# A change to a kernel

A Trainium2 kernel in Tile for eight cores. Each change is traced through the code before it is run; then its result is given, and at the end why.

## The inputs

From the reference program:

~~~python
kernel_name = 'mk_vit_tower_cls_d1_tok_img768_r4_f1ec3d'
~~~

The reference program's inputs, by name, type and shape, before any split over the cores:

~~~text
x: bfloat16 [64, 3, 96, 96]
cls_tok: bfloat16 [1, 1, 192]
L0_tok_W: bfloat16 [192, 768]
L0_tok_b: bfloat16 [192]
L0_attn_qkv_w: bfloat16 [576, 192]
L0_attn_qkv_b: bfloat16 [576]
L0_attn_ln_g: bfloat16 [192]
L0_attn_ln_b: bfloat16 [192]
L0_ffn_f_know: bfloat16 [128, 192, 128]
L0_ffn_r_know: bfloat16 [128, 128, 192]
L0_ffn_W_fk: bfloat16 [192, 64]
L0_ffn_b_fk: bfloat16 [64]
L0_ffn_W_rk: bfloat16 [192, 64]
L0_ffn_b_rk: bfloat16 [64]
L0_ffn_emb_fk: bfloat16 [128, 64]
L0_ffn_emb_rk: bfloat16 [128, 64]
~~~

## The kernel

This version passes the check below. Lines that stand in the diff are not repeated here, as marked.

~~~python
from contextlib import ExitStack
import ml_dtypes
import numpy as np
import concourse.bass as bass
from concourse import mybir
BF = mybir.dt.bfloat16
F32 = mybir.dt.float32
U16 = mybir.dt.uint16
U32 = mybir.dt.uint32
ACT = mybir.ActivationFunctionType
ALU = mybir.AluOpType
AX = mybir.AxisListType
NG = 9
SKEW = 1
TILES = ((0, 3), (3, 3), (6, 2))
def input_shard_spec():
    return {"x": (("core_a", "core_b", "hbm"), None, None, None)}
def _tables():
    c = np.arange(128)
    ident = np.eye(128, dtype=np.float32)
    pack = np.zeros((128, 32), np.float32)
    pack[c, (127 - c) // 4] = 16.0 ** ((127 - c) % 2)
    mask3 = np.zeros((128, 3), np.float32)
    for h in range(3):
        mask3[37 * h:37 * h + 37, h] = 1.0
    ind = np.zeros((128, 111), np.float32)
    n = np.arange(111) % 37
    ind[0] = n != 0
    ind[1] = n == 0
    c15 = np.broadcast_to(15.0 * np.arange(NG), (128, NG))
    half = np.stack([((127 - c) % 4) < 2, ((127 - c) % 4) >= 2], 1).astype(np.float32)
# ... lines 32 to 48 stand in the diff
        cst = st.enter_context(tc.sbuf_pool(name="cst", bufs=1))
# ... lines 50 to 62 stand in the diff
        gb = cst.tile([96, 2, 2], BF, name="gb")
        wr = cst.tile([96, 2, 2, 64], BF, name="wr")
        emb = cst.tile([128, 2, 64], BF, name="emb")
        qb = cst.tile([97, 576], BF, name="qb")
        wrT = cst.tile([64, 2, 193], BF, name="wrT")
        sel = cst.tile([72, NG * 128], BF, name="sel")
        xrows = x.rearrange("b c (hp py) w -> (b c hp) (py w)", py=16)
        xs = [shp.tile([18 * ni, 1536], BF, name=f"x{t}", offset=3072 * t) for t, (b0, ni) in enumerate(TILES)]
# ... lines 71 to 113 stand in the diff
            nc.vector.memset(pT[t][:, :, :, 0:1], 0.0)
            X.append(cst.tile([97, 2, 3, 186], BF, name=f"X{t}"))
# ... lines 116 to 218 stand in the diff
            rs = sm.tile([111, 1], F32, name="rs", tag="rs" + tag)
            nc.vector.bn_stats(bs[0:nt], src)
            nc.vector.bn_aggr(mv[0:nt], bs[0:nt])
            if first:
                nc.scalar.activation(rs[0:nt], mv[0:nt, 1:2], ACT.Ln, bias=eps[0:nt, 1:2], scale=1.0 + 1e-5)
            else:
# ... lines 225 to 232 stand in the diff
                xs[t][:].rearrange("p (y w q) -> p y w q", y=16, q=16))
            p = ps([128, 2, 6 * ni, 18], BF)
            for w in range(2):
                for k in range(6):
                    nc.tensor.transpose(
                        p[:, w, ni * k:ni * k + ni, :].rearrange("p b c -> p (b c)"),
# ... lines 239 to 244 stand in the diff
            nc.tensor.matmul(p[0:nt], lhsT=ind[0:2, 0:nt], rhs=bc[:], start=False, stop=True)
            hT[t] = h = wk.tile([111, 192], F32, name="h", bufs=3)
            nc.scalar.copy(h[0:nt], p[0:nt])
        def s2(t, ni, nt):
            h = hT[t]
            mv, rs = ln_stats(h[0:nt], nt, "a", True)
            xn = wk.tile([111, 192], BF, name="xn")
            nc.vector.tensor_scalar(xn[0:nt], h[0:nt], mv[0:nt, 0:1], rs[0:nt], op0=ALU.subtract, op1=ALU.mult)
            p = ps([96, 2, 112], BF)
            for c in range(2):
                nc.tensor.transpose(p[:, c, 0:nt], xn[0:nt, 96 * c:96 * c + 96], ident[0:nt, 0:nt])
            for c in range(2):
                dst = X[t][0:96, c, 0:ni, 74:111]
                src = p[:, c, 0:nt].rearrange("p (b n) -> p b n", n=37)
                if c:
                    nc.scalar.activation(dst, src, ACT.Identity, bias=gbf[:, 1, c:c + 1], scale=gbf[:, 0, c:c + 1])
                else:
                    nc.vector.tensor_scalar(dst, src, gbf[:, 0, c:c + 1], gbf[:, 1, c:c + 1], op0=ALU.mult, op1=ALU.add)
# ... lines 263 to 269 stand in the diff
                    n = 0
                    for b, src in ((0, X[t]), (1, TX[t])):
                        for c in range(2):
                            kk = 96 + c
                            rhs = src[0:kk, c, 0:ni, 74:111] if b == 0 else src[0:kk, c, 0:ni, :]
                            nc.tensor.matmul(
                                p[:, hg, 0:nt],
                                lhsT=wqk[a][b][0:kk, c, 4 * hg:4 * hg + 4].rearrange("p h s d -> p (h s d)"),
                                rhs=rhs, start=(n == 0), stop=(n == 3))
                            n += 1
                if a == 0:
                    q = Qm[t][:]
                    dst = bass.AP(q.tensor, q.offset, [q.ap[0], [334, 3], [148, ni], [1, 37]])
# ... lines 283 to 298 stand in the diff
            nc.vector.tensor_tensor(D[0:nt], Sv, mx[0:nt].unsqueeze(3).to_broadcast([nt, 4, 3, 37]), op=ALU.subtract)
            PP[t] = P = wk.tile([111, 4, 111], BF, name="P")
            nc.scalar.activation(P[0:nt].rearrange("p r n -> p (r n)"), D[0:nt].rearrange("p r g k -> p (r g k)"), ACT.Exp)
        def s4v(t, ni, nt):
            for i in range(ni):
                p = ps([111, 4, 3, 16])
                for g in range(3):
                    for c in range(2):
                        kk = 96 + c
                        nc.tensor.matmul(
                            p[:, :, g, :], lhsT=X[t][0:kk, c, i, 74 - 37 * g:185 - 37 * g],
                            rhs=wv[0:kk, c, :, g, :], start=(c == 0), stop=(c == 1))
                (nc.vector.tensor_copy if i == 1 else nc.scalar.copy)(V[t][:, i, :, 0:48], p[:].rearrange("p r g d -> p r (g d)"))
        def s5(t, ni, nt):
            P, h = PP[t], hT[t]
            p = ps([111, 4, 112], BF)
            for r in range(4):
                nc.tensor.transpose(p[:, r, 0:nt], P[0:nt, r, :], ident[0:nt, 0:nt])
            q = PT[t][:]
            dst = bass.AP(q.tensor, q.offset, [q.ap[0], [333, 4], [148, ni], [1, 37]])
            (nc.scalar.copy if t == 1 else nc.vector.tensor_copy)(dst, p[:, :, 0:nt].rearrange("p r (i n) -> p r i n", n=37))
            U = ps([111, 4, 51])
            for r in range(4):
                for i in range(ni):
                    nc.tensor.matmul(U[0:nt, r, :], lhsT=PT[t][:, 333 * r + 111 * i:333 * r + 111 * i + nt], rhs=V[t][:, i, r, :], start=(i == 0), stop=(i == ni - 1))
            rc = sm.tile([111, 4, 3], F32, name="rc")
            nc.vector.reciprocal(rc[0:nt], U[0:nt, :, 48:51])
            h1T[t] = h1 = wk.tile([111, 192], F32, name="h1", bufs=3)
            hv = h1[0:nt].rearrange("p (g r d) -> p r g d", g=3, r=4)
            nc.vector.tensor_tensor(hv, U[0:nt, :, 0:48].rearrange("p r (g d) -> p r g d", g=3),
                                    rc[0:nt].unsqueeze(3).to_broadcast([nt, 4, 3, 16]), op=ALU.mult)
            nc.vector.tensor_add(h1[0:nt], h1[0:nt], h[0:nt])
        def s6(t, ni, nt):
            h1 = h1T[t]
            mv, rs = ln_stats(h1[0:nt], nt, "b", False)
            x2S[t] = x2 = wk.tile([111, 192], BF, name="x2")
            x2v = x2[0:nt].rearrange("p (j d) -> p j d", j=6)
            nc.vector.tensor_scalar(x2v, h1[0:nt].rearrange("p (d j) -> p j d", j=6), mv[0:nt, 0:1], rs[0:nt], op0=ALU.subtract, op1=ALU.mult)
            p = ps([96, 2, 112], BF)
            for c in range(2):
                nc.tensor.transpose(p[:, c, 0:nt], x2[0:nt, 96 * c:96 * c + 96], ident[0:nt, 0:nt])
            nc.scalar.copy(x2T[t][0:96, :, 0:nt], p[:, :, 0:nt])
            LT[t] = L = ps([111, 2, 128])
            for c in range(2):
                kk = 96 + c
                nc.tensor.matmul(L[0:nt].rearrange("p s n -> p (s n)"), lhsT=x2T[t][0:kk, c, 0:nt], rhs=mr[0:kk, c, :], start=(c == 0), stop=(c == 1))
        def s7(t, ni, nt):
            L, x2 = LT[t], x2S[t]
            x2v = x2[0:nt].rearrange("p (j d) -> p j d", j=6)
            m8 = sm.tile([111, 2, 8], F32, name="m8")
            i8 = sm.tile([111, 2, 8], U32, name="i8")
            ng = sm.tile([111, 2], F32, name="ng")
            exT[t] = ex = sm.tile([111, 2, 4], F32, name="ex")
            es = sm.tile([111, 2], F32, name="es")
            zs = sm.tile([111, 2], F32, name="zs")
            ej = wk.tile([111, 128], BF, name="ej")
            for s in range(2):
                nc.vector.max(m8[0:nt, s, :], L[0:nt, s, :])
            nc.gpsimd.tensor_scalar_mul(ng[0:nt], m8[0:nt, :, 0], -1.0)
# ... lines 358 to 385 stand in the diff
            for s in range(2):
                p = ps([128, NG, 32])
                for g in range(NG):
                    nc.tensor.matmul(p[:, g, :], lhsT=sel[:, 128 * g:128 * g + 128], rhs=tp[:, s, :], start=True, stop=True)
                if s:
# ... lines 391 to 408 stand in the diff
            for k in range(4):
                nc.vector.tensor_scalar_mul(hw[0:nt, :, k, :], hs[0:nt], ex[0:nt, 1, k:k + 1])
            p = ps([128, 4, 112], BF)
# ... lines 412 to 421 stand in the diff
                for j in range(4):
                    nc.tensor.matmul_sparse(accs[t][:], lhsT=zr[t][:, j, :], tags=tgT[t][:, 1, g, :], rhs=R[:, g, :, j, :],
                                            start=(g == 0 and j == 0), stop=(g == NG - 1 and j == 3))
        for t, (b0, ni) in enumerate(TILES):
            nt = 37 * ni
            nc.vector.scalar_tensor_tensor(mine[0:nt, t, :], accs[t][0:nt], rdT[t][0:nt, 1:2], h1T[t][0:nt], op0=ALU.mult, op1=ALU.add)
        every = shp.tile([128, 8, 3, 192], BF, name="every", offset=0)
        ev = every[:].rearrange("p r t d -> p r (t d)")
        with tc.collective(replica_groups=[list(range(8))], shared_outs=[ev], sems=1) as cc:
            (recv,) = cc.sems
            cc.remote_dma_broadcast_einops(ev, mine[:].rearrange("p t d -> p (t d)"), remote_sem=recv, repeat="R p f -> S p R f")
            cc.wait_inc(recv, 16, acquire=[ev])
        of = out[:, :, :].rearrange("(r b) n d -> r (b n) d", r=8)
        for t, (b0, ni) in enumerate(TILES):
            nt = 37 * ni
            cut = 96 if t < 2 else 64
            for lo, hi in ((0, cut), (cut, nt)):
                nc.sync.dma_start(
                    out=of[:, 37 * b0 + lo:37 * b0 + hi, :].rearrange("r p d -> p r d"),
                    in_=every[lo:hi, :, t, :])
~~~

## The check

Each version is built for the chip and then run in the instruction-level simulator with its race detector on. The run must end, and the outputs must be finite and agree with the reference within bounds. A version can fail by a data race, a semaphore race, a deadlock, NaN or inf, wrong values, a read of memory that it has not written, or a refusal by the build. The simulator fills memory that was never written with NaN and refuses most reads of bytes that still belong to an earlier tile. Tile gives a tile its slot at its first write; tiles of one tag take their slots in the order in which the code first writes them, while other ready work may be reordered; a deadlock over slots is found when the kernel is built.

## Change 1, to the kernel above

~~~diff
--- before.py
+++ after.py
@@ -32,17 +32,18 @@
     sel = np.zeros((128, NG, 4, 32), np.float32)
     for r in range(72):
         sel[r, (r % 36) // 4, r % 4, :] = 256.0 if r >= 36 else 1.0
-    tb = np.concatenate([ident, pack, mask3, ind, c15], axis=1)
     ks = np.where((c % 32) < 16, 0.3, -0.05)[:, None]
-    tf = np.concatenate([ks, mask3, half, np.full((128, 1), 65535.0)], axis=1)
-    return tb.astype(ml_dtypes.bfloat16), np.ascontiguousarray(tf.astype(np.float32)), sel[:72].reshape(72, -1).astype(ml_dtypes.bfloat16)
+    hm = (c[:, None] // 32 == np.arange(4)[None, :]).astype(np.float32)
+    tf = np.concatenate([ks, mask3, half, np.full((128, 1), 65535.0), hm], axis=1)
+    tb = np.concatenate([ident, pack, ind, c15], axis=1).astype(ml_dtypes.bfloat16)
+    tf = np.ascontiguousarray(tf.astype(np.float32)).view(ml_dtypes.bfloat16)
+    return np.concatenate([tb, tf], axis=1), sel[:72].reshape(72, -1).astype(ml_dtypes.bfloat16)
 def kernel(tc, ins, outs):
     nc = tc.nc
     out = outs[0]
-    tb_np, tf_np, sel_np = _tables()
+    tb_np, sel_np = _tables()
     sel_d = nc.inline_tensor(sel_np, name="sel_const")
     tb_d = nc.inline_tensor(tb_np, name="tb_const")
-    tf_d = nc.inline_tensor(tf_np, name="tf_const")
     x = ins["x"]
     f_know, r_know = ins["L0_ffn_f_know"], ins["L0_ffn_r_know"]
     with ExitStack() as st:
@@ -50,13 +51,11 @@
         shp = st.enter_context(tc.sbuf_pool(name="shp", bufs=1))
         wk = st.enter_context(tc.sbuf_pool(name="wk", bufs=2))
         sm = st.enter_context(tc.sbuf_pool(name="sm", bufs=3))
-        pg = st.enter_context(tc.psum_pool(name="pg", bufs=4))
-        psc = st.enter_context(tc.psum_pool(name="psc", bufs=1))
+        pg = st.enter_context(tc.psum_pool(name="pg", bufs=6))
+        psc = st.enter_context(tc.psum_pool(name="psc", bufs=2))
         def ps(shape, dt=F32):
             return pg.tile(shape, dt, name="pst", tag="pst")
-        nc.scalar.preload_act_table_set("natural_log_exp_and_others")
         tb = cst.tile([128, tb_np.shape[1]], BF, name="tb")
-        tf = cst.tile([128, tf_np.shape[1]], F32, name="tf")
         tokw = cst.tile([96, 2, 768], BF, name="tokw")
         qkvw = cst.tile([96, 6, 192], BF, name="qkvw")
         bc = cst.tile([2, 192], BF, name="bc")
@@ -71,43 +70,65 @@
         def load_x(eng, t):
             b0, ni = TILES[t]
             eng.dma_start(out=xs[t][:], in_=xrows[18 * b0:18 * (b0 + ni), :])
-        load_x(nc.sync, 0)
-        nc.scalar.dma_start(out=tb[:], in_=tb_d[:, :])
-        nc.scalar.dma_start(out=tokw[:], in_=ins["L0_tok_W"].rearrange("(a p) d -> p a d", p=96))
-        load_x(nc.sync, 1)
-        nc.sync.dma_start(out=qkvw[:], in_=ins["L0_attn_qkv_w"].rearrange("(a p) d -> p a d", p=96))
-        nc.scalar.dma_start(out=bc[0:1, :], in_=ins["L0_tok_b"].rearrange("(o d) -> o d", o=1))
-        nc.scalar.dma_start(out=bc[1:2, :], in_=ins["cls_tok"].rearrange("a b d -> (a b) d"))
-        nc.sync.dma_start(out=qb[96:97, :], in_=ins["L0_attn_qkv_b"].rearrange("(o d) -> o d", o=1))
-        with nc.allow_non_contiguous_dma(reason="small per-partition vectors"):
-            nc.sync.dma_start(out=gb[:, 0, :], in_=ins["L0_attn_ln_g"].rearrange("(c p) -> p c", p=96))
-            nc.sync.dma_start(out=gb[:, 1, :], in_=ins["L0_attn_ln_b"].rearrange("(c p) -> p c", p=96))
-        nc.sync.dma_start(out=tf[:], in_=tf_d[:, :])
-        load_x(nc.sync, 2)
-        for s, nm in enumerate(("fk", "rk")):
+        def row(v):
+            return v.rearrange("(o d) -> o d", o=1)
+        def router_loads(s, nm):
             nc.sync.dma_start(out=wr[:, :, s, :], in_=ins[f"L0_ffn_W_{nm}"].rearrange("(c p) s -> p c s", p=96))
             nc.sync.dma_start(out=emb[:, s, :], in_=ins[f"L0_ffn_emb_{nm}"][:, :])
             with nc.allow_non_contiguous_dma(reason="small per-partition vectors"):
                 nc.sync.dma_start(out=wrT[:, s, 192:193], in_=ins[f"L0_ffn_b_{nm}"].rearrange("(p o) -> p o", o=1))
-        nc.sync.dma_start(out=sel[:], in_=sel_d[:, :])
+        load_x(nc.sync, 0)
+        nc.scalar.dma_start(out=tb[:], in_=tb_d[:, :])
+        nc.sync.dma_start(out=tokw[:], in_=ins["L0_tok_W"].rearrange("(a p) d -> p a d", p=96))
+        load_x(nc.scalar, 1)
+        nc.scalar.preload_act_table_set("natural_log_exp_and_others")
+        nc.sync.dma_start(out=qkvw[:], in_=ins["L0_attn_qkv_w"].rearrange("(a p) d -> p a d", p=96))
+        nc.sync.dma_start(out=bc[0:1, :], in_=row(ins["L0_tok_b"]))
+        nc.sync.dma_start(out=bc[1:2, :], in_=ins["cls_tok"].rearrange("a b d -> (a b) d"))
+        with nc.allow_non_contiguous_dma(reason="small per-partition vectors"):
+            nc.sync.dma_start(out=gb[:, 0, :], in_=ins["L0_attn_ln_g"].rearrange("(c p) -> p c", p=96))
+            nc.sync.dma_start(out=gb[:, 1, :], in_=ins["L0_attn_ln_b"].rearrange("(c p) -> p c", p=96))
+        nc.sync.dma_start(out=qb[96:97, :], in_=row(ins["L0_attn_qkv_b"]))
+        load_x(nc.sync, 2)
+        F = cst.tile([128, NG, 4, 6, 128], BF, name="F")
+        R = cst.tile([128, NG, 4, 4, 192], BF, name="R")
+        def zero(eng, ap):
+            eng.memset(ap.bitcast(U32), 0)
+        def zero_rows(W):
+            w4 = W[:].rearrange("p g t j r -> p g t (j r)")
+            zero(nc.gpsimd, w4[96:128, 0:8, 3, :])
+            zero(nc.gpsimd, w4[64:128, 8, :, :])
+        def expert_loads(W, src, j, g):
+            if g < 8:
+                for s in range(4):
+                    np_ = 96 if s == 3 else 128
+                    nc.sync.dma_start(
+                        out=W[0:np_, g, s].rearrange("p j r -> p (j r)"),
+                        in_=src[15 * g + 4 * s:15 * g + 4 * s + np_ // 32].rearrange("b (p j) r -> (b p) (j r)", j=j))
+            else:
+                for b in range(2):
+                    nc.sync.dma_start(
+                        out=W[32 * b:32 * b + 32, g].rearrange("p t j r -> p t (j r)"),
+                        in_=src[15 * g + 4 * b:15 * g + 4 * b + 4].rearrange("n (p j) r -> p n (j r)", j=j))
+        zero_rows(F)
+        for g in range(NG):
+            expert_loads(F, f_know, 6, g)
+            if g == 0:
+                router_loads(0, "fk")
+                router_loads(1, "rk")
+                nc.sync.dma_start(out=sel[:], in_=sel_d[:, :])
+        ident = tb[:, 0:128]
+        pack = tb[:, 128:160]
+        ind = tb[:, 160:271]
+        c15 = tb[:, 271:280]
+        tf = tb[:, 280:302].bitcast(F32)
+        ks, hmask, c65535, hm = tf[:, 0:1], tf[:, 4:6], tf[:, 6:7], tf[:, 7:11]
         wqk = [[cst.tile([97, 2, 12, 2, 16], BF, name=f"w{a}{b}") for b in range(2)] for a in range(2)]
         wv = cst.tile([97, 2, 4, 3, 16], BF, name="wv")
-        F = cst.tile([128, NG, 4, 6, 128], BF, name="F")
-        R = cst.tile([128, NG, 4, 4, 192], BF, name="R")
-        for W, src, j in ((F, f_know, 6), (R, r_know, 4)):
-            for g in range(NG):
-                for b in range(4 if g < 8 else 2):
-                    nr = 3 if b == 3 else 4
-                    n0 = 15 * g + 4 * b
-                    nc.sync.dma_start(
-                        out=W[32 * b:32 * b + 32, g, 0:nr].rearrange("p t j r -> p t (j r)"),
-                        in_=src[n0:n0 + nr].rearrange("n (p j) r -> p n (j r)", j=j))
-        def zero(eng, ap):
-            eng.memset(ap.bitcast(U32), 0)
         for a in range(2):
             for b in range(2):
                 zero(nc.gpsimd if a else nc.vector, wqk[a][b][:].rearrange("p c h s d -> p (c h s d)"))
-        pT, X, TX, Qm, PT, V, x2T, zf, zr = [], [], [], [], [], [], [], [], []
+        pT, X, TX, Qm, Kz, PT, V, x2T, zf, zr = ([] for _ in range(10))
         for t, (b0, ni) in enumerate(TILES):
             nt = 37 * ni
             pT.append(cst.tile([128, 6, ni, 37], BF, name=f"pT{t}"))
@@ -116,103 +137,101 @@
             zero(nc.vector if t == 0 else nc.gpsimd, X[t][:].rearrange("p c i n -> p (c i n)"))
             nc.gpsimd.memset(X[t][96:97, 1, :, 74:111], 1.0)
             x2T.append(cst.tile([97, 2, 111], BF, name=f"x2T{t}"))
-            nc.gpsimd.memset(x2T[t][96:97, :, :], 1.0)
+            nc.gpsimd.memset(x2T[t][96:97, 1, :], 1.0)
             if t < 2:
                 TX.append(cst.tile([97, 2, 3, 37], BF, name=f"TX{t}"))
                 Qm.append(cst.tile([128, 3, 334], BF, name=f"Qm{t}"))
                 zero(nc.gpsimd, Qm[t][:].rearrange("p g n -> p (g n)"))
+                Kz.append(cst.tile([128, 3, 3, 4, 37], BF, name=f"Kz{t}"))
                 PT.append(cst.tile([111, 1332], BF, name=f"PT{t}"))
                 zero(nc.gpsimd, PT[t][:])
                 V.append(cst.tile([111, 3, 4, 51], BF, name=f"V{t}"))
+                nc.gpsimd.tensor_copy(
+                    V[t][:, :, :, 48:51].rearrange("p i h k -> p (i h) k"),
+                    tf[0:111, 1:4].unsqueeze(1).to_broadcast([111, 12, 3]))
             zf.append(cst.tile([128, 6, 128], BF, name=f"zf{t}"))
             nc.gpsimd.memset(zf[t][:, :, nt:128], 0.0)
             zr.append(cst.tile([128, 4, 128], BF, name=f"zr{t}"))
             nc.gpsimd.memset(zr[t][:, :, nt:128], 0.0)
-        for t in range(2):
-            nc.gpsimd.tensor_copy(
-                V[t][:, :, :, 48:51].rearrange("p i h k -> p (i h) k"),
-                tf[0:111, 1:4].unsqueeze(1).to_broadcast([111, 12, 3]))
-        for buf in (TX, Qm, PT, V):
+        for buf in (TX, Qm, Kz, PT, V):
             buf.append(buf[0])
         mine = cst.tile([128, 3, 192], BF, name="mine")
         zero(nc.gpsimd, mine[:].rearrange("p t d -> p (t d)"))
-        for W in (F, R):
-            w4 = W[:].rearrange("p g t j r -> p g t (j r)").bitcast(U32)
-            nc.gpsimd.memset(w4[96:128, :, 3, :], 0)
-            nc.gpsimd.memset(w4[64:96, 8, :, :], 0)
-            nc.gpsimd.memset(w4[96:128, 8, 0:3, :], 0)
-        ident = tb[:, 0:128]
-        pack = tb[:, 128:160]
-        m3 = tf[:, 1:4]
-        ind = tb[:, 163:274]
-        c15 = tb[:, 274:283]
-        hmask = tf[:, 4:6]
-        ks = tf[:, 0:1]
-        c65535 = tf[:, 6:7]
+        zero_rows(R)
+        for g in range(NG):
+            expert_loads(R, r_know, 4, g)
         eps = cst.tile([128, 2], F32, name="eps")
         nc.vector.memset(eps[:, 0:1], 1e-5)
         nc.vector.memset(eps[:, 1:2], 1e-10)
         wt = cst.tile([128, 6, 192], BF, name="wt")
-        for half in range(2):
-            p = ps([128, 3, 192], BF)
-            for k in range(3):
-                for a in range(2):
-                    d0 = (3 * half + k) * 128
-                    nc.tensor.transpose(p[:, k, 96 * a:96 * a + 96], tokw[:, a, d0:d0 + 128], ident[0:96, 0:96])
-            (nc.vector.tensor_copy if half else nc.scalar.copy)(wt[:, 3 * half:3 * half + 3, :], p[:])
-        for a in range(2):
+        gbf = cst.tile([96, 2, 2], F32, name="gbf")
+        mr = cst.tile([97, 2, 256], BF, name="mr")
+        def prep_tok():
+            for half in range(2):
+                p = ps([128, 3, 192], BF)
+                for k in range(3):
+                    for a in range(2):
+                        d0 = (3 * half + k) * 128
+                        nc.tensor.transpose(p[:, k, 96 * a:96 * a + 96], tokw[:, a, d0:d0 + 128], ident[0:96, 0:96])
+                (nc.vector.tensor_copy if half else nc.scalar.copy)(wt[:, 3 * half:3 * half + 3, :], p[:])
+        def prep_qkv():
+            for a in range(2):
+                p = ps([96, 2, 192], BF)
+                for c in range(2):
+                    for e in range(2):
+                        nc.tensor.transpose(p[:, c, 96 * e:96 * e + 96], qkvw[:, 2 * a + e, 96 * c:96 * c + 96], ident[0:96, 0:96])
+                src = p[:].rearrange("p c (h d) -> p c h d", h=12)
+                nc.vector.tensor_copy(wqk[a][0][0:96, :, :, 0, :], src)
+                nc.scalar.copy(wqk[a][1][0:96, :, :, 1, :], src)
             p = ps([96, 2, 192], BF)
             for c in range(2):
                 for e in range(2):
-                    nc.tensor.transpose(p[:, c, 96 * e:96 * e + 96], qkvw[:, 2 * a + e, 96 * c:96 * c + 96], ident[0:96, 0:96])
-            src = p[:].rearrange("p c (h d) -> p c h d", h=12)
-            nc.vector.tensor_copy(wqk[a][0][0:96, :, :, 0, :], src)
-            nc.scalar.copy(wqk[a][1][0:96, :, :, 1, :], src)
-        p = ps([96, 2, 192], BF)
-        for c in range(2):
-            for e in range(2):
-                nc.tensor.transpose(p[:, c, 96 * e:96 * e + 96], qkvw[:, 4 + e, 96 * c:96 * c + 96], ident[0:96, 0:96])
-        for c in range(2):
-            nc.vector.tensor_copy(
-                wv[0:96, c].rearrange("p h g d -> p g h d"),
-                p[:, c].rearrange("p (g h d) -> p g h d", g=3, h=4))
-        for a in range(2):
-            for b in range(2):
-                nc.gpsimd.tensor_copy(wqk[a][b][96:97, 1, :, b, :], qb[96:97, 192 * a:192 * a + 192].rearrange("o (h d) -> o h d", h=12))
-        nc.gpsimd.tensor_copy(wv[96:97, 1].rearrange("p h g d -> p g h d"), qb[96:97, 384:576].rearrange("o (g h d) -> o g h d", g=3, h=4))
-        gbf = cst.tile([96, 2, 2], F32, name="gbf")
-        nc.vector.tensor_copy(gbf[:], gb[:])
-        ss = cst.tile([128, 2], F32, name="ss")
-        junk = cst.tile([128, 64], F32, name="junk")
-        embn = cst.tile([128, 2, 64], BF, name="embn")
-        for s in range(2):
-            nc.scalar.activation(junk[:], emb[:, s, :], ACT.Square, accum_out=ss[:, s:s + 1])
-        nc.vector.tensor_scalar_max(ss[:], ss[:], 1e-37)
-        nc.scalar.activation(ss[:], ss[:], ACT.Ln)
-        nc.scalar.activation(ss[:], ss[:], ACT.Exp, scale=0.5)
-        nc.vector.tensor_scalar_add(ss[:], ss[:], 1e-8)
-        nc.vector.reciprocal(ss[:], ss[:])
-        for s in range(2):
-            nc.vector.tensor_scalar_mul(embn[:, s, :], emb[:, s, :], ss[:, s:s + 1])
-        embT = cst.tile([64, 2, 128], BF, name="embT")
-        p = ps([64, 2, 128], BF)
-        for s in range(2):
-            nc.tensor.transpose(p[:, s, :], embn[:, s, :], ident)
-        nc.vector.tensor_copy(embT[:], p[:])
-        p = ps([64, 2, 2, 96], BF)
-        for s in range(2):
-            for c in range(2):
-                nc.tensor.transpose(p[:, s, c, :], wr[:, c, s, :], ident[0:96, 0:96])
-        for s in range(2):
-            nc.vector.tensor_copy(wrT[:, s, 0:192].rearrange("p (j d) -> p j d", j=6),
-                                  p[:, s].rearrange("p c d -> p (c d)").rearrange("p (d j) -> p j d", j=6))
-        mr = cst.tile([97, 2, 256], BF, name="mr")
-        for c in range(2):
-            p = ps([97, 256])
-            kk = 96 + c
-            for s in range(2):
-                nc.tensor.matmul(p[0:kk, 128 * s:128 * s + 128], lhsT=wrT[:, s, 96 * c:96 * c + kk], rhs=embT[:, s, :], start=True, stop=True)
-            nc.vector.tensor_copy(mr[0:kk, c, :], p[0:kk, :])
+                    nc.tensor.transpose(p[:, c, 96 * e:96 * e + 96], qkvw[:, 4 + e, 96 * c:96 * c + 96], ident[0:96, 0:96])
+            for c in range(2):
+                nc.vector.tensor_copy(
+                    wv[0:96, c].rearrange("p h g d -> p g h d"),
+                    p[:, c].rearrange("p (g h d) -> p g h d", g=3, h=4))
+            for a in range(2):
+                for b in range(2):
+                    nc.gpsimd.tensor_copy(wqk[a][b][96:97, 1, :, b, :], qb[96:97, 192 * a:192 * a + 192].rearrange("o (h d) -> o h d", h=12))
+            nc.gpsimd.tensor_copy(wv[96:97, 1].rearrange("p h g d -> p g h d"), qb[96:97, 384:576].rearrange("o (g h d) -> o g h d", g=3, h=4))
+            nc.vector.tensor_copy(gbf[:], gb[:])
+        def prep_router():
+            ss = cst.tile([128, 2], F32, name="ss")
+            junk = cst.tile([128, 64], F32, name="junk")
+            embn = cst.tile([128, 2, 64], BF, name="embn")
+            for s in range(2):
+                nc.scalar.activation(junk[:], emb[:, s, :], ACT.Square, accum_out=ss[:, s:s + 1])
+            nc.vector.tensor_scalar_max(ss[:], ss[:], 1e-37)
+            nc.scalar.activation(ss[:], ss[:], ACT.Ln)
+            nc.scalar.activation(ss[:], ss[:], ACT.Exp, scale=0.5)
+            nc.vector.tensor_scalar_add(ss[:], ss[:], 1e-8)
+            nc.vector.reciprocal(ss[:], ss[:])
+            for s in range(2):
+                nc.vector.tensor_scalar_mul(embn[:, s, :], emb[:, s, :], ss[:, s:s + 1])
+            embT = cst.tile([64, 2, 128], BF, name="embT")
+            p = ps([64, 2, 128], BF)
+            for s in range(2):
+                nc.tensor.transpose(p[:, s, :], embn[:, s, :], ident)
+            for s in range(2):
+                e, q = embT[:, s], p[:, s]
+                nc.vector.tensor_copy(
+                    bass.AP(e.tensor, e.offset, [e.ap[0], [15, 8], [4, 4], [1, 4]]),
+                    bass.AP(q.tensor, q.offset, [q.ap[0], [15, 8], [1, 4], [4, 4]]))
+                nc.vector.tensor_copy(e[:, 120:128], q[:, 120:128])
+            p = ps([64, 2, 2, 96], BF)
+            for s in range(2):
+                for c in range(2):
+                    nc.tensor.transpose(p[:, s, c, :], wr[:, c, s, :], ident[0:96, 0:96])
+            for s in range(2):
+                nc.vector.tensor_copy(wrT[:, s, 0:192].rearrange("p (j d) -> p j d", j=6),
+                                      p[:, s].rearrange("p c d -> p (c d)").rearrange("p (d j) -> p j d", j=6))
+            for c in range(2):
+                p = ps([97, 256])
+                kk = 96 + c
+                for s in range(2):
+                    nc.tensor.matmul(p[0:kk, 128 * s:128 * s + 128], lhsT=wrT[:, s, 96 * c:96 * c + kk], rhs=embT[:, s, :], start=True, stop=True)
+                nc.vector.tensor_copy(mr[0:kk, c, :], p[0:kk, :])
         def ln_stats(src, nt, tag, first):
             bs = sm.tile([111, nc.vector.BN_STATS_DIM], F32, name="bs", tag="bs" + tag)
             mv = sm.tile([111, nc.vector.BN_AGGR_DIM], F32, name="mv", tag="mv" + tag)
@@ -225,8 +244,8 @@
                 nc.scalar.activation(rs[0:nt], mv[0:nt, 1:2], ACT.Ln, bias=eps[0:nt, 0:1])
             nc.scalar.activation(rs[0:nt], rs[0:nt], ACT.Exp, scale=-0.5)
             return mv, rs
-        hT, KT, PP, h1T, x2S, LT, rt, tgT, exT, rdT = ([None] * 3 for _ in range(10))
-        def s1(t, ni, nt):
+        hT, KT, PP, h1T, x2S, LT, rt, tgT, exT, rdT, hpT = ([None] * 3 for _ in range(11))
+        def s1a(t, ni, nt):
             xr = wk.tile([54, 2, 3, 256], BF, name="xr")
             nc.vector.tensor_copy(
                 xr[0:18 * ni].rearrange("p a b (y q) -> p y (a b) q", q=16),
@@ -239,6 +258,7 @@
                         xr[0:18 * ni, w].rearrange("p s q -> p (s q)")[:, 128 * k:128 * k + 128], ident[0:18 * ni, 0:18 * ni])
                 dst = pT[t][:, :, :, 1:37].rearrange("p k b (n w) -> p w (k b) n", w=2)[:, w]
                 (nc.scalar.copy if w else nc.vector.tensor_copy)(dst, p[:, w])
+        def s1b(t, ni, nt):
             p = ps([111, 192])
             for k in range(6):
                 nc.tensor.matmul(p[0:nt], lhsT=pT[t][:, k].rearrange("p b n -> p (b n)"), rhs=wt[:, k, :], start=(k == 0), stop=False)
@@ -263,7 +283,7 @@
             nc.vector.tensor_add(TX[t][:, :, 0:ni, :], X[t][:, :, 0:ni, 73:110], X[t][:, :, 0:ni, 74:111])
             nc.vector.tensor_add(TX[t][:, :, 0:ni, :], TX[t][:, :, 0:ni, :], X[t][:, :, 0:ni, 75:112])
         def s3(t, ni, nt):
-            KT[t] = K = wk.tile([128, 3, 111], BF, name="K")
+            K = wk.tile([128, 3, 111], BF, name="K")
             for a in range(2):
                 p = ps([128, 3, 111])
                 for hg in range(3):
@@ -283,16 +303,17 @@
                     nc.scalar.copy(dst, p[:, :, 0:nt].rearrange("p g (i n) -> p g i n", n=37))
                 else:
                     nc.scalar.mul(K[:, :, 0:nt], p[:, :, 0:nt], ks)
+                    for r in range(4):
+                        nc.vector.tensor_scalar_mul(
+                            Kz[t][:, :, 0:ni, r, :], K[:, :, 0:nt].rearrange("p g (i n) -> p g i n", n=37), hm[:, r:r + 1])
         def s4(t, ni, nt):
-            S = psc.tile([128, 4, 512], F32, name="S")
-            Sv = S[0:nt, :, 0:111].rearrange("p r (g k) -> p r g k", g=3)
+            S = psc.tile([128, 512], F32, name="S")
             for hg in range(3):
                 for i in range(ni):
-                    for r in range(4):
-                        nc.tensor.matmul(
-                            Sv[:, r, hg, :], lhsT=Qm[t][32 * r:32 * r + 32, hg, 111 * i:111 * i + nt],
-                            rhs=KT[t][32 * r:32 * r + 32, hg, 37 * i:37 * i + 37],
-                            start=(i == 0), stop=(i == ni - 1))
+                    nc.tensor.matmul(
+                        S[0:nt, 148 * hg:148 * hg + 148], lhsT=Qm[t][:, hg, 111 * i:111 * i + nt],
+                        rhs=Kz[t][:, hg, i].rearrange("p r n -> p (r n)"), start=(i == 0), stop=(i == ni - 1))
+            Sv = S[0:nt, 0:444].rearrange("p (g r k) -> p r g k", g=3, r=4)
             mx = sm.tile([111, 4, 3], F32, name="mx")
             nc.vector.tensor_reduce(mx[0:nt], Sv, axis=AX.X, op=ALU.max)
             D = wk.tile([111, 4, 3, 37], F32, name="D")
@@ -358,28 +379,18 @@
             for s in range(2):
                 nc.vector.max_index(i8[0:nt, s, :], m8[0:nt, s, :], L[0:nt, s, :])
                 nc.scalar.activation(ex[0:nt, s, :], m8[0:nt, s, 0:4], ACT.Exp, bias=ng[0:nt, s:s + 1], accum_out=es[0:nt, s:s + 1])
-            xw = wk.tile([111, 6, 4, 32], BF, name="xw")
-            for k in range(4):
-                nc.vector.tensor_scalar_mul(xw[0:nt, :, k, :], x2v, ex[0:nt, 0, k:k + 1])
-            p = ps([128, 6, 112], BF)
-            for j in range(6):
-                nc.tensor.transpose(p[:, j, 0:nt], xw[0:nt, j].rearrange("p k d -> p (k d)"), ident[0:nt, 0:nt])
-            nc.scalar.copy(zf[t][:, 0:3, 0:nt], p[:, 0:3, 0:nt])
-            nc.vector.tensor_copy(zf[t][:, 3:6, 0:nt], p[:, 3:6, 0:nt])
             u = sm.tile([111, 2, NG, 4], F32, name="u")
             v = sm.tile([111, 2, NG, 4], F32, name="v")
-            A = sm.tile([111, 2, 2, NG, 4], BF, name="A")
-            i4 = sm.tile([111, 2, 4], F32, name="i4")
-            nc.gpsimd.tensor_copy(i4[0:nt], i8[0:nt, :, 0:4])
-            nc.gpsimd.tensor_tensor(u[0:nt], i4[0:nt].unsqueeze(2).to_broadcast([nt, 2, NG, 4]),
+            A = sm.tile([111, 2, 2, NG * 4], BF, name="A")
+            nc.vector.tensor_tensor(u[0:nt], i8[0:nt, :, 0:4].unsqueeze(2).to_broadcast([nt, 2, NG, 4]),
                                     c15[0:nt].unsqueeze(1).unsqueeze(3).to_broadcast([nt, 2, NG, 4]), op=ALU.subtract)
-            nc.gpsimd.tensor_scalar(v[0:nt], u[0:nt], 15.0, 0.0, op0=ALU.subtract, op1=ALU.min)
+            nc.vector.tensor_scalar(v[0:nt], u[0:nt], 15.0, 0.0, op0=ALU.subtract, op1=ALU.min)
             nc.vector.scalar_tensor_tensor(u[0:nt], u[0:nt], 0.0, v[0:nt], op0=ALU.is_ge, op1=ALU.mult)
-            for hf in range(2):
-                nc.gpsimd.tensor_scalar_mul(A[0:nt, :, hf], u[0:nt], hmask[0:nt, hf:hf + 1])
+            nc.vector.tensor_tensor(A[0:nt], u[0:nt].rearrange("p s g k -> p s (g k)").unsqueeze(2).to_broadcast([nt, 2, 2, NG * 4]),
+                                    hmask[0:nt].unsqueeze(1).unsqueeze(3).to_broadcast([nt, 2, 2, NG * 4]), op=ALU.mult)
             p = ps([72, 2, 32])
             for s in range(2):
-                nc.tensor.matmul(p[:, s, :], lhsT=A[0:nt, s].rearrange("p f g k -> p (f g k)"), rhs=pack[0:nt], start=True, stop=True)
+                nc.tensor.matmul(p[:, s, :], lhsT=A[0:nt, s].rearrange("p f g -> p (f g)"), rhs=pack[0:nt], start=True, stop=True)
             tp = wk.tile([72, 2, 32], BF, name="tp")
             nc.scalar.copy(tp[:], p[:])
             tgT[t] = tg = wk.tile([128, 2, NG, 32], U16, name="tg", bufs=3)
@@ -391,18 +402,32 @@
                     nc.scalar.activation(tg[:, s], p[:], ACT.Identity, bias=c65535)
                 else:
                     nc.vector.tensor_scalar_add(tg[:, s], p[:], 65535.0)
+            xw = wk.tile([111, 6, 4, 32], BF, name="xw")
+            for k in range(4):
+                if k < 2:
+                    nc.vector.tensor_scalar_mul(xw[0:nt, :, k, :], x2v, ex[0:nt, 0, k:k + 1])
+                else:
+                    nc.scalar.mul(xw[0:nt, :, k, :], x2v, ex[0:nt, 0, k:k + 1])
+            p = ps([128, 6, 112], BF)
+            for j in range(6):
+                nc.tensor.transpose(p[:, j, 0:nt], xw[0:nt, j].rearrange("p k d -> p (k d)"), ident[0:nt, 0:nt])
+            nc.scalar.copy(zf[t][:, 0:3, 0:nt], p[:, 0:3, 0:nt])
+            nc.vector.tensor_copy(zf[t][:, 3:6, 0:nt], p[:, 3:6, 0:nt])
             for s in range(2):
                 nc.scalar.activation(ej[0:nt], L[0:nt, s, :], ACT.Exp, bias=ng[0:nt, s:s + 1], accum_out=zs[0:nt, s:s + 1])
             rdT[t] = rd = sm.tile([111, 2], F32, name="rd")
             nc.vector.scalar_tensor_tensor(rd[0:nt], zs[0:nt], 1e-8, es[0:nt], op0=ALU.mult, op1=ALU.add)
             nc.vector.reciprocal(rd[0:nt], rd[0:nt])
-        def s8(t, ni, nt):
-            tg, rd, ex = tgT[t], rdT[t], exT[t]
-            hp = ps([128, 128])
-            for g in range(NG):
+        def s8(t, part):
+            tg = tgT[t]
+            if part == 0:
+                hpT[t] = ps([128, 128])
+            for g in range(3 * part, 3 * part + 3):
                 for j in range(6):
-                    nc.tensor.matmul_sparse(hp[:], lhsT=zf[t][:, j, :], tags=tg[:, 0, g, :], rhs=F[:, g, :, j, :],
+                    nc.tensor.matmul_sparse(hpT[t][:], lhsT=zf[t][:, j, :], tags=tg[:, 0, g, :], rhs=F[:, g, :, j, :],
                                             start=(g == 0 and j == 0), stop=(g == NG - 1 and j == 5))
+        def s9(t, ni, nt):
+            rd, ex, hp = rdT[t], exT[t], hpT[t]
             hs = wk.tile([111, 4, 32], BF, name="hs")
             nc.scalar.mul(hs[0:nt], hp[0:nt].rearrange("p (r j) -> p j r", j=4), rd[0:nt, 0:1])
             hw = wk.tile([111, 4, 4, 32], BF, name="hw")
@@ -412,10 +437,49 @@
             for j in range(4):
                 nc.tensor.transpose(p[:, j, 0:nt], hw[0:nt, j].rearrange("p k r -> p (k r)"), ident[0:nt, 0:nt])
             nc.scalar.copy(zr[t][:, :, 0:nt], p[:, :, 0:nt])
-        stages = (s1, s2, s3, s4, s4v, s5, s6, s7, s8)
-        order = sorted((k + SKEW * t, t, k) for k in range(len(stages)) for t in range(3))
-        for _, t, k in order:
-            stages[k](t, TILES[t][1], 37 * TILES[t][1])
+        def run(stage, t):
+            stage(t, TILES[t][1], 37 * TILES[t][1])
+        prep_tok()
+        run(s1a, 0)
+        run(s1b, 0)
+        prep_qkv()
+        run(s1a, 1)
+        run(s2, 0)
+        run(s1b, 1)
+        run(s1a, 2)
+        run(s3, 0)
+        run(s2, 1)
+        run(s4, 0)
+        run(s1b, 2)
+        run(s4v, 0)
+        run(s3, 1)
+        run(s2, 2)
+        run(s5, 0)
+        run(s4, 1)
+        run(s4v, 1)
+        prep_router()
+        run(s6, 0)
+        run(s3, 2)
+        run(s5, 1)
+        run(s7, 0)
+        run(s4, 2)
+        run(s4v, 2)
+        run(s6, 1)
+        s8(0, 0)
+        run(s5, 2)
+        s8(0, 1)
+        run(s7, 1)
+        s8(0, 2)
+        run(s6, 2)
+        run(s9, 0)
+        s8(1, 0)
+        run(s7, 2)
+        s8(1, 1)
+        s8(1, 2)
+        run(s9, 1)
+        for part in range(3):
+            s8(2, part)
+        run(s9, 2)
         accs = [ps([128, 192]) for t in range(3)]
         for g in range(NG):
             for t in range(3):
~~~

### Trace

1. Diff inventory, in order.
 - `_tables`: the fp32 table is viewed as bf16 and appended to `tb`; `mask3` leaves the bf16 part; a head mask `hm` [128,4] joins.
 - Pools: `pg` goes 4 to 6 bufs, `psc` 1 to 2.
 - Loads: reordered over sync and scalar; expert weights go to a new (block, slot) layout in `F` and `R`; `zero_rows` replaces the old memsets.
 - Constants: new column slices of `tb`; new `Kz` tiles; `V` mask copy moved; `x2T` ones row only for c=1.
 - Preparation becomes `prep_tok`, `prep_qkv`, `prep_router`; `embT` gets a permuted copy.
 - `s1` is split; `s3` writes `Kz`; `s4` uses one bank and 128-row matmuls.
 - `s7`: tag arithmetic moves to VectorE, `xw` work moves later; `s8` is split into three parts plus `s9`; explicit order replaces the sort.

2. Table columns. 128+32+111+9 = 280 bf16 columns; the fp32 part is 1+3+2+1+4 = 11 columns, 22 bf16, total 302. Slices `0:128`, `128:160`, `160:271`, `271:280`, `280:302` match. The byte offset is 560, a multiple of 4, so the `bitcast(F32)` is aligned, as the Trainium skill's SBUF page requires. In `tf`: ks 0, mask3 1:4, half 4:6, 65535 at 6, hm 7:11, and the slices agree. Could a low half of an fp32 look like a bf16 NaN? 65535.0 is 0x477FFF00, low half 0xFF00, exponent 254, finite; 0.3 and -0.05 end in 0x999A and 0xCCCD, finite.

3. Expert layout. Before, partition block b, slot t held expert 15g+4b+t. Now `W[0:np_, g, s]` takes `src[15 * g + 4 * s:...]` with "(b p)", so block b, slot t holds 15g+4t+b. Do the tags still name the right expert? The tags derive from the position in L, and `embT` is permuted: destination 15g+4a+c takes source 15g+a+4c, so position 4b+t carries expert 15g+4t+b. It matches for both `s`, and both `F` and `R` use the same loader.

4. The 16-wide window over stride 15 overlaps. For g=0, a=c=3 writes column 15 from column 15, and g=1, a=c=0 writes 15 from 15: the same value. The last, g=7, reaches column 120 from 120, and the following copy of `120:128` writes it again identically on the same engine. Group 8 loads 4b+t untransposed, agreeing with the unpermuted copy. The bias column of `wrT` is multiplied by `embT` too, so it permutes with it; the softmax sum `zs` does not depend on column order.

5. Uninitialized bytes in `F`/`R`. For g<8, s=3 loads 3 experts into partitions 0:96, and `w4[96:128, 0:8, 3, :]` zeroes the rest. For g=8 DMAs fill 0:64 of all four slots, and `w4[64:128, 8, :, :]` zeroes the rest. The DMA and memset regions are disjoint, so no order is needed. "(b p)" merges: the stride of b is 32 times the stride of p for both 6x128 and 4x192.

6. `x2T` row 96, c=0 is no longer written. Is it read? `lhsT=x2T[t][0:kk, c, 0:nt]` with kk=96 for c=0 stops at row 95; c=1 reads row 96, set to 1. Closed.

7. `s4`. K is [128,3,111]; `Kz[t][:, :, 0:ni, r, :]` gets K times `hm[:, r]`, one 32-row block per r. The 128-row product with `Qm` therefore keeps only head r's rows. The first trip hg=0, i=0 reads `Qm` columns 0:111 and writes S 0:148; hg=2 writes 296:444. S is 2048 bytes, one bank. `start` at hg=1 clears the bank's bits while hg=0 already has its last term, and the data stay; the PSUM page says only bits are cleared. Matmuls complete in program order per the TensorE page. `Sv` regroups 444 columns to (r, g, k), which is the shape of `D`.

8. t=2 borrows buffer 0. `run(s4, 0)` precedes `run(s3, 2)`, so `Qm[0]`, `Kz[0]` are read before being rewritten. For t=2, windows 0:74 and 111:185 see blocks at 0 and 148, so the stale third block at 296 stays outside. `run(s5, 0)` precedes `run(s4v, 2)` and `run(s5, 2)`; `run(s3, 0)` precedes `run(s2, 2)` for `TX`. Tile's access tracking supplies the waits.

9. PSUM space: 6+2 = 8 banks. The largest `pst` tile is `[128, 6, 112]` BF, 1344 bytes. SBUF growth is mainly `Kz`, 2664 bytes twice, minus `tf`. `F` and `R` are 110592 bytes together, and the printed small tiles leave a margin well over 5 KiB under about 208 KiB.

10. Deadlock over six `pst` slots? `hpT[0]` is written at `s8(0, 0)` and held to `s9`. Then come two tiles in `s5(2)`, and four in `s7(1)`: in a strict rotation the fourth would want hp0's slot. hp0's release needs `s8(0, 1)`, `s8(0, 2)` and the `hs` multiply with `rd`, none of which needs a later `pst` tile, and such ready work may be ordered ahead. With a free pool only L1 and hp0 are long-lived, leaving four. L's last readers, the `zs` activations, need only L and `ng`. At the end three `accs` follow `s9(2)`, where no hp or L remains needed. No cycle is visible.

11. SBUF rotation: `ex`, `rd`, `tg`, `h`, `h1` have three slots for three t. P and `x2` have two: s4(0), s5(0), s4(1), s5(1), s4(2) never holds three P, and s7(0) ends before s6(2).

12. `s7` operands. `u` subtracts bf16 `c15` from uint32 `i8` on VectorE; integers are converted to fp32 and are exact below 2^24. The broadcasts agree: [nt,2,9,4], then [nt,2,2,36] from `u` and `hmask`. `A[0:nt, s]` gives 72 columns in (f, g, k) order as before. All of these start at partition 0 in SBUF. `nc.scalar.mul` with an fp32 column as scale is legal.

13. Producers before readers: `prep_tok` before `s1b(0)`; `prep_qkv` (`gbf`, `wqk`, `wv`) before `s2(0)`, `s3(0)`, `s4v(0)`; `prep_router` (`mr`) before `s6(0)`. `V`'s mask copy follows the definition of `tf`. `s8` writes hp only between `start` at g=0 and `stop` at g=8, in its own bank.

14. Weighing. Nothing followed to a failure. The riskiest new access is the transposed expert layout, closed by the `[1, 4], [4, 4]` source pattern for `embT`; next is the slot pressure of `hpT`, closed by its release not needing any later tile. The forecast is a pass, with remaining doubt in the scheduling of PSUM slots and in builder rules not shown.

Verdict before the run: it passes the check (chance of passing: 85 in 100).

### Result

The version was refused by the build.

~~~text
AssertionError: TensorCopy output 0 (embT_638): the access pattern [[256, 64], [15, 8], [4, 4], [1, 4]] ([step, count] pairs, steps in elements) names some elements more than once. No semaphore wait can go between two writes of one instruction, and bass does not define which of them stays (an accumulating DMA loses additions). Name each element once, or split the instruction into several, each waiting for the one before to complete.
~~~

## Trying a fix

Step 4 already found this overlap but took equal values for permission. The refused `[15, 8], [4, 4], [1, 4]` output of `embT` is that 16-wide window at stride 15. A repair can omit the last corner, keep the permutation and write columns 0 to 119 once; the printed `Qm` and `PT` patterns are disjoint.

~~~diff
--- before.py
+++ after.py
@@ -216,7 +216,9 @@
             for s in range(2):
                 e, q = embT[:, s], p[:, s]
-                nc.vector.tensor_copy(
-                    bass.AP(e.tensor, e.offset, [e.ap[0], [15, 8], [4, 4], [1, 4]]),
-                    bass.AP(q.tensor, q.offset, [q.ap[0], [15, 8], [1, 4], [4, 4]]))
+                for a0, na, n in ((0, 3, 4), (3, 1, 3)):
+                    ea, qa = e[:, 4 * a0:128], q[:, a0:128]
+                    nc.vector.tensor_copy(
+                        bass.AP(ea.tensor, ea.offset, [ea.ap[0], [15, 8], [4, na], [1, n]]),
+                        bass.AP(qa.tensor, qa.offset, [qa.ap[0], [15, 8], [1, na], [4, n]]))
                 nc.vector.tensor_copy(e[:, 120:128], q[:, 120:128])
             p = ps([64, 2, 2, 96], BF)
~~~

The first copy fills offsets 0 to 11 of each group of 15, the second 12 to 14 from source offsets 3, 7 and 11. Eight groups give 120 distinct columns, and the existing copy gives the last eight. No tile or byte is added; two more small VectorE copies are. The refusal came at build time, so a later builder rule, a PSUM slot deadlock or a numeric fault may have stayed hidden; a pass is likelier. Chance of passing: 79 in 100.

The patched version was refused by the build.

~~~text
ValueError: Not enough space for pool "sm" with 4.3125 kb per partition, max_allocated=0 in MemoryType.SB. There was 2.65625 kb per partition left
Pool allocated at kernel.py:53
~~~

### A second try, on top of the first

The first fault is gone: the overlap message no longer appears, and SBUF space that it hid now shows. Pool "sm" needs 4.3125 kb per partition and finds 2.65625 kb, so 1.65625 kb, or 1696 bytes, are missing. Step 9 promised a margin. The change set this off with `Kz.append(cst.tile(...))` inside `if t < 2`: 3 * 3 * 4 * 37 bf16 elements are 2664 bytes, taken twice. A repair must free at least 1696 bytes. One `Kz` suffices, because `run(s4, 0)` precedes `run(s3, 1)` and `run(s4, 1)` precedes `run(s3, 2)`: each use is read before the next is written. Shrinking `xr` or the `sm` rotation would also free bytes, but `xr` is written for t=1 early, and `u`, `v` and `A` together leave almost no margin.

~~~diff
--- before.py
+++ after.py
@@ -143,5 +143,5 @@
                 Qm.append(cst.tile([128, 3, 334], BF, name=f"Qm{t}"))
                 zero(nc.gpsimd, Qm[t][:].rearrange("p g n -> p (g n)"))
-                Kz.append(cst.tile([128, 3, 3, 4, 37], BF, name=f"Kz{t}"))
+                Kz.append(Kz[0] if t else cst.tile([128, 3, 3, 4, 37], BF, name="Kz0"))
                 PT.append(cst.tile([111, 1332], BF, name=f"PT{t}"))
                 zero(nc.gpsimd, PT[t][:])
~~~

Freeing 2664 bytes covers the missing 1696 and leaves about 960. Every `s3` rewrites blocks 0 to ni - 1 for all four heads, and `s4` reads only those, so no stale block enters. Tile makes the next `Kz` write wait for the earlier matmuls, which need nothing later, so no cycle arises. PSUM slot scheduling and numeric behaviour of the change remain untested, since both refusals stopped the build first. Chance of passing: 80 in 100.

The patched version passed the check.

The run confirms both patches together, in the simulator and not on a chip. Together they cure both faults. The split copy keeps the permutation. The shared `Kz` gives up one buffer, so the `Kz` writes of `run(s3, 1)` must wait for the matmuls of `run(s4, 0)`, and those of `run(s3, 2)` for `run(s4, 1)`. The split alone did not pass; the shared `Kz` was never run alone.

## Why change 1 failed

The deciding rule comes from the first message: one instruction may name each output element once, and equal values are no exemption. The old dense `nc.vector.tensor_copy(embT[:], p[:])` obeyed it. The second refusal gives the other rule: all SBUF pools open at once must fit together in a partition, with every buffer of each tag counted and tiles that `offset=` puts on the same bytes counted once. Before the change no `Kz` tiles took space.

On a chip. The build refuses this version, so no program exists and nothing reaches a chip.

The trace in hindsight. Step 4 went wrong. It found the fault's exact place, "The 16-wide window over stride 15 overlaps", and closed it with "the same value". The equality holds: the source for a=c=3 is 15g+15, as it is for a=c=0 of the next group. It was assumed, without a rule, that equal values make a repeated output element legal inside one instruction.

The printed counts showed the repeat: eight groups of sixteen make 128 names, while the highest column is 120, so there are 121 elements. The Trainium skill's DMA page states naming each element once for a DMA destination; for a VectorE output the message supplies the rule. Step 4's other overlap, column 120 rewritten by `e[:, 120:128]`, lies between two instructions, which that rule does not forbid.

Step 14 then named this copy's source pattern as what closes the risk, when the same copy's output was what the build refused.

Step 9 was also false: it named `Kz` as the main growth but claimed a margin "well over 5 KiB" without adding a total. The second refusal showed a shortage instead. The first refusal had hidden it, and the patched version needed the shared `Kz` as well as the split copy.

To carry over. When a change writes a tile through a hand-built access pattern, compare the number of names with the number of distinct output elements inside each single instruction. A step smaller than the span of the inner dimensions is a reason to count, not a proof of a repeat: `[1, 4], [4, 4]` interleaves and names sixteen distinct elements, while `[15, 8]` over a dense window of sixteen repeats seven. Where an output element is repeated, equal values do not make that acceptable to the build. When a change adds tiles, add up the SBUF total, each tag's largest tile times its buffers and tiles that share bytes through `offset=` only once, before claiming a margin.
